# A change to a kernel

A Trainium2 kernel in raw Bass for eight cores. Each change is traced through the code before it is run; then its result is given, and at the end why.

## The inputs

From the reference program:

~~~python
kernel_name = 'mk_seq_postln_d1_jaxref_2048_64ac91'
~~~

The reference program's inputs, by name, type and shape, before any split over the cores:

~~~text
L0_attn_x: float32 [1, 8192, 2048]
L0_attn_Wq: float32 [2048, 2048]
L0_attn_Wk: float32 [2048, 2048]
L0_attn_Wv: float32 [2048, 2048]
L0_attn_Wo: float32 [2048, 2048]
L0_attn_dog_params: float32 [32, 7]
L0_attn_sinks: float32 [32]
L0_ffn_weight: float32 [2048, 2048]
L0_ffn_lora_A: float32 [8, 16, 2048]
L0_ffn_lora_B: float32 [8, 2048, 16]
L0_ffn_router_w: float32 [8, 2048]
~~~

## The kernel

This version passes the check below.

~~~python
import numpy as np
import contextlib
import collections
import concourse.bass as bass
import concourse.mybir as mybir
from concourse.bass_utils import run_bass_kernel_spmd
F32 = mybir.dt.float32
BF16 = mybir.dt.bfloat16
ALU = mybir.AluOpType
ACT = mybir.ActivationFunctionType
NCORES = 8
DM = 2048
TOWN = 1024
TALL = 1536
NPAIR = 16
NI = 16
BIG = 1.0e30
HUGE = 3.0e38
EPS = 1e-5
SCALE = 64 ** -0.5
SQ2 = float(np.sqrt(2.0))
GW = 768
ENGINE_SEM = {"T": "sT", "V": "sV", "S": "sS", "G": "sG"}
DMA_RING = {"Y": [f"dY{i}" for i in range(12)], "G": [f"dG{i}" for i in range(8)]}
ALL_SEMS = list(ENGINE_SEM.values()) + DMA_RING["Y"] + DMA_RING["G"]
class Plan:
    def __init__(self):
        self.queue = {e: [] for e in "TVSGY"}
        self.value = {s: 0 for s in ALL_SEMS}
        self.waited = {e: {} for e in "TVSGY"}
        self.turn = {"Y": 0, "G": 0}
    def put(self, eng, fn, after=(), mark=False, dma=False):
        after = [t for t in after if t is not None]
        signal = None
        if dma:
            ring = DMA_RING[eng]
            sem = ring[self.turn[eng] % len(ring)]
            self.turn[eng] += 1
            if self.value[sem]:
                after.append((sem, self.value[sem]))
            self.value[sem] += 16
            signal = (sem, 16)
        elif mark:
            sem = ENGINE_SEM[eng]
            self.value[sem] += 1
            signal = (sem, 1)
        waits = []
        for s, v in after:
            if eng == "T" and s == "sT":
                continue
            if self.waited[eng].get(s, 0) < v:
                self.waited[eng][s] = v
                waits.append((s, v))
        self.queue[eng].append((fn, waits, signal))
        return (signal[0], self.value[signal[0]]) if signal else None
    def emit(self, block, sems):
        def runner(items):
            def run(eng):
                for fn, waits, signal in items:
                    for s, v in waits:
                        eng.wait_ge(sems[s], v)
                    ins = fn(eng)
                    if signal is not None:
                        ins.then_inc(sems[signal[0]], signal[1])
            return run
        block.tensor(runner(self.queue["T"]))
        block.vector(runner(self.queue["V"]))
        block.scalar(runner(self.queue["S"]))
        block.gpsimd(runner(self.queue["G"]))
        block.sync(runner(self.queue["Y"]))
class Feed:
    def __init__(self):
        self.work = collections.deque()
        self.debt = 0.0
    def add(self, name, gen):
        self.work.append((name, gen))
    def one(self):
        try:
            self.debt -= next(self.work[0][1])
        except StopIteration:
            self.work.popleft()
    def run(self, cols):
        self.debt += cols
        while self.work and self.debt > 0:
            self.one()
        if not self.work:
            self.debt = 0.0
    def until(self, names):
        while any(name in names for name, _ in self.work):
            self.one()
    def drain(self):
        while self.work:
            self.one()
        self.debt = 0.0
def build_program(nc):
    x_in = nc.dram_tensor("xt", [3 * 128, NI * 512], F32, kind="ExternalInput")
    xr_in = nc.dram_tensor("xr", [TOWN, DM], F32, kind="ExternalInput")
    wq_in = nc.dram_tensor("wq", [NPAIR * 128, NI * 128], F32, kind="ExternalInput")
    wk_in = nc.dram_tensor("wk", [NPAIR * 128, NI * 128], F32, kind="ExternalInput")
    wv_in = nc.dram_tensor("wv", [8 * 128, NI * 256], F32, kind="ExternalInput")
    wo_in = nc.dram_tensor("wo", [4 * 128, NI * 512], F32, kind="ExternalInput")
    wt_in = nc.dram_tensor("wt", [4 * 128, NI * 512], F32, kind="ExternalInput")
    ar_in = nc.dram_tensor("ar", [128, NI * 136], F32, kind="ExternalInput")
    bt_in = nc.dram_tensor("bt", [128, DM], F32, kind="ExternalInput")
    dog_in = nc.dram_tensor("dog", [32, 8], F32, kind="ExternalInput")
    snk_in = nc.dram_tensor("snk", [128, 32], F32, kind="ExternalInput")
    cid_in = nc.dram_tensor("cid", [32, 4], F32, kind="ExternalInput")
    y_out = nc.dram_tensor("y", [TOWN, DM], F32, kind="ExternalOutput")
    g_dram = nc.dram_tensor("gscr", [2 * 32, GW], F32, kind="Internal")
    NB = 106400
    sb = nc.alloc_sbuf_tensor("sb", [128, NB], BF16)
    sf = sb.bitcast(F32)
    NF = NB // 2
    top = [0]
    def take(n):
        off = top[0]
        top[0] += (n + 15) // 16 * 16
        assert top[0] <= NB, top[0]
        return off
    XT = [take(8192) for _ in range(3)]
    AT = take(16384)
    WO0 = take(8192)
    LATE0 = top[0]
    WK, WQ = [0, 0], [0, 0]
    WK[0], WQ[0] = take(2048), take(2048)
    WK[1], WQ[1] = take(2048), take(2048)
    WV = [take(4096) for _ in range(2)]
    LATE1 = top[0]
    KT = [take(1536) for _ in range(2)]
    QT = [take(1024) for _ in range(2)]
    VS = [take(3072) for _ in range(2)]
    PB = [take(642) for _ in range(6)]
    PT = [[take(2560) for _ in range(2)] for _ in range(2)]
    BI = [[take(2 * 642) for _ in range(2)] for _ in range(2)]
    HB = [[take(2 * 512) for _ in range(2)] for _ in range(2)]
    SX = [take(2 * 642) for _ in range(4)]
    LATE2 = top[0]
    IDB = take(128)
    NSK = take(2 * 32)
    STA = [take(2 * 8) for _ in range(4)]
    LNS = [take(2 * 32) for _ in range(8)]
    DGP = SX[3]
    SETUP = PT[0][0]
    WO = [WO0] + XT
    R1 = [WV[0], WK[0], WV[1], WK[1]] + [LATE1 + 4096 * t for t in range(4)]
    WT = [LATE1 + 16384, WO0, XT[0], XT[1]]
    ART = LATE1 + 16384 + 8192
    BTT = ART + 2176
    YB = [BTT + 2048, BTT + 4096]
    SCX = [YB[1] + 2048 + 128 * k for k in range(4)]
    SCT = [SCX[3] + 128 + 128 * k for k in range(8)]
    RTS = [SCT[7] + 128 + 128 * k for k in range(2)]
    assert LATE0 + 16384 <= LATE1 and RTS[1] + 128 <= LATE2
    def b(off, *dims, row=0, rows=128):
        return bass.AP(sb, row * NB + off, [[NB, rows]] + [list(d) for d in dims])
    def f(off, *dims, row=0, rows=128):
        return bass.AP(sf, row * NF + off // 2, [[NF, rows]] + [list(d) for d in dims])
    ctx = contextlib.ExitStack()
    psP = [ctx.enter_context(nc.psum_tensor(f"psP{i}", [128, 512], F32)) for i in range(2)]
    psT = [ctx.enter_context(nc.psum_tensor(f"psT{i}", [128, 1024], BF16)) for i in range(2)]
    psS = [ctx.enter_context(nc.psum_tensor(f"psS{i}", [128, 1024], F32)) for i in range(2)]
    sems = {s: ctx.enter_context(nc.semaphore(s)) for s in ALL_SEMS}
    def p(t, off, *dims, row=0, rows=128):
        pitch = 512 if t is psP[0] or t is psP[1] else 1024
        return bass.AP(t, row * pitch + off, [[pitch, rows]] + [list(d) for d in dims])
    plan = Plan()
    put = plan.put
    def load_cast(dst, src, row0, cols, width, after=(), c0=0):
        return put("G", lambda g: g.dma_start(
            out=b(dst, [1, width]),
            in_=bass.AP(src, row0 * cols + c0, [[cols, 128], [1, width]])),
            after=after, dma=True)
    wk_tok, wq_tok, wv_tok = {}, {}, {}
    wk_done, wq_done, wv_done = {}, {}, {}
    x_tok = [[None] * 4 for _ in range(3)]
    def load_wk(pr):
        wk_tok[pr] = load_cast(WK[pr % 2], wk_in, pr * 128, NI * 128, 2048,
                               after=[wk_done.get(pr - 2)])
    def load_wq(pr):
        wq_tok[pr] = load_cast(WQ[pr % 2], wq_in, pr * 128, NI * 128, 2048,
                               after=[wq_done.get(pr - 2)])
    def load_wv(g):
        wv_tok[g] = load_cast(WV[g % 2], wv_in, g * 128, NI * 256, 4096,
                              after=[wv_done.get(g - 2)])
    def load_x(blk):
        for q in range(4):
            x_tok[blk][q] = load_cast(XT[blk] + q * 2048, x_in, blk * 128, NI * 512, 2048,
                                      c0=q * 2048)
    t_dog = put("Y", lambda y: y.dma_start(out=f(DGP, [1, 8], rows=32), in_=dog_in.ap()),
                dma=True)
    t_cid = put("Y", lambda y: y.dma_start(out=f(DGP + 16, [1, 4], rows=32), in_=cid_in.ap()),
                dma=True)
    t_snk = put("Y", lambda y: y.dma_start(out=f(NSK, [1, 32]), in_=snk_in.ap()), dma=True)
    load_wk(0)
    load_x(0)
    load_wv(0)
    load_x(1)
    load_wq(0)
    regs = {}
    def fill_zero(g):
        regs["zero"] = g.alloc_register("fillzero")
        return g.reg_mov(regs["zero"], 0.0)
    put("G", fill_zero)
    t_i0 = put("G", lambda g: g.memset(b(IDB, [1, 128]), 1.0), mark=True)
    t_id = put("G", lambda g: g.affine_select(
        b(IDB, [1, 128]), b(IDB, [1, 128]), [[-1, 128]], ALU.is_equal, regs["zero"],
        base=0, channel_multiplier=1), after=[t_i0], mark=True)
    DST, TA, TB, GG, GH = [SETUP + 2 * GW * k for k in range(5)]
    t_dst = put("G", lambda g: g.iota(f(DST, [1, GW], rows=32), [[-1, GW]], base=639,
                                      channel_multiplier=0,
                                      allow_small_or_imprecise_dtypes=True), mark=True)
    load_wk(1)
    load_x(2)
    load_wq(1)
    load_wv(1)
    def col(k, n=1, step=1):
        return f(DGP + 2 * k, [step, n], rows=32)
    def vop(fn, *after):
        return put("V", fn, after=after, mark=True)
    def sop(fn, *after):
        return put("S", fn, after=after, mark=True)
    t_neg = vop(lambda v: v.tensor_scalar_mul(f(NSK, [1, 32]), f(NSK, [1, 32]), -1.0), t_snk)
    z = col(1, 2, 3)
    mu = col(2, 2, 3)
    az, ez, dz, eq, lz, sp, ac, nb_, na1, ncc, flg = (
        col(12, 2), col(14, 2), col(16, 2), col(18, 2), col(20, 2), col(22, 2), col(24, 2),
        col(26, 2), col(28), col(29), col(30))
    t = vop(lambda v: v.tensor_scalar_mul(az, z, -1.0), t_dog)
    t = vop(lambda v: v.tensor_tensor(az, az, z, ALU.min), t)
    t = sop(lambda s: s.activation(ez, az, ACT.Exp), t)
    t = vop(lambda v: v.tensor_scalar_add(dz, ez, 1.0), t)
    tl = sop(lambda s: s.activation(lz, dz, ACT.Ln), t)
    t = vop(lambda v: v.tensor_scalar_add(dz, dz, -1.0), t, tl)
    t = vop(lambda v: v.tensor_single_scalar(eq, dz, 0.0, ALU.is_equal), t)
    t = vop(lambda v: v.tensor_tensor(dz, dz, eq, ALU.add), t)
    t = vop(lambda v: v.tensor_tensor(lz, lz, eq, ALU.add), t, tl)
    t = vop(lambda v: v.reciprocal(dz, dz), t)
    t = vop(lambda v: v.tensor_tensor(lz, lz, dz, ALU.mult), t)
    t = vop(lambda v: v.tensor_tensor(lz, lz, ez, ALU.mult), t)
    t = vop(lambda v: v.scalar_tensor_tensor(out=sp, in0=z, scalar=0.0, in1=lz,
                                             op0=ALU.max, op1=ALU.add), t)
    t = vop(lambda v: v.tensor_scalar_mul(sp, sp, SQ2), t)
    t = vop(lambda v: v.reciprocal(ac, sp), t)
    t_ab = vop(lambda v: v.scalar_tensor_tensor(out=nb_, in0=mu, scalar=-1.0, in1=ac,
                                                op0=ALU.mult, op1=ALU.mult), t)
    t_n1 = vop(lambda v: v.tensor_scalar_mul(na1, col(0), -1.0), t_dog)
    t_n2 = vop(lambda v: v.tensor_scalar_mul(ncc, col(6), -1.0), t_dog)
    t_fl = vop(lambda v: v.tensor_scalar(flg, col(8), 0.0, BIG, ALU.is_equal, ALU.mult), t_cid)
    def row(off, c0=0, n=GW):
        return f(off + 2 * c0, [1, n], rows=32)
    t1 = sop(lambda s: s.activation(row(TA), row(DST), ACT.Square, bias=col(26),
                                    scale=col(24)), t_dst, t_ab)
    t1 = sop(lambda s: s.activation(row(TA), row(TA), ACT.Exp, scale=-1.0), t1)
    t2 = sop(lambda s: s.activation(row(TB), row(DST), ACT.Square, bias=col(27),
                                    scale=col(25)), t_dst, t_ab)
    t2 = sop(lambda s: s.activation(row(TB), row(TB), ACT.Exp, scale=-1.0), t2)
    t = vop(lambda v: v.tensor_scalar(row(GG), row(TA), na1, ncc, ALU.mult, ALU.add),
            t1, t_n1, t_n2)
    t = vop(lambda v: v.scalar_tensor_tensor(out=row(GG), in0=row(TB), scalar=col(3),
                                             in1=row(GG), op0=ALU.mult, op1=ALU.add), t, t2)
    t = vop(lambda v: v.memset(row(GG, 0, 128), BIG), t)
    t = vop(lambda v: v.memset(row(GG, 640, GW - 640), BIG), t)
    t_gh = vop(lambda v: v.tensor_scalar(row(GH), row(GG), flg, None, ALU.add), t, t_fl)
    t_g = [put("Y", lambda y, k=k: y.dma_start(
        out=bass.AP(g_dram, k * 32 * GW, [[GW, 32], [1, GW]]), in_=row([GG, GH][k])),
        after=[t_gh], dma=True) for k in range(2)]
    t_pz = [vop(lambda v, k=k: v.memset(p(psS[k], 640, [1, 1]), 0.0)) for k in range(2)]
    bias_tok, halo_tok = {}, {}
    ttr_last, ttr_halo_last, sink_tok = {}, {}, {}
    def load_bias(pr):
        for hh in range(2):
            h = 2 * pr + hh
            sink_tok[pr, hh] = put("S", lambda s, h=h, pr=pr, hh=hh: s.activation(
                f(BI[pr % 2][hh] + 2 * 640, [1, 1]), f(NSK + 2 * h, [1, 1]), ACT.Copy),
                after=[t_neg, ttr_last.get(pr - 2)], mark=True)
            bias_tok[pr, hh] = put("Y", lambda y, h=h, pr=pr, hh=hh: y.dma_start(
                out=f(BI[pr % 2][hh], [1, 640]),
                in_=bass.AP(g_dram, h * GW, [[1, 128], [1, 640]])),
                after=[t_g[0], ttr_last.get(pr - 2)], dma=True)
            halo_tok[pr, hh] = put("Y", lambda y, h=h, pr=pr, hh=hh: y.dma_start(
                out=f(HB[pr % 2][hh], [1, 512]),
                in_=bass.AP(g_dram, (32 + h) * GW, [[1, 128], [1, 512]])),
                after=[t_g[1], ttr_halo_last.get(pr - 2)], dma=True)
    load_bias(0)
    banks = list(psP)
    bank_free = dict.fromkeys(range(2))
    bank_ready = collections.deque(range(2))
    def next_bank():
        k = bank_ready.popleft()
        return k, banks[k]
    def release(k, tok):
        bank_free[k] = tok
        bank_ready.append(k)
        return tok
    def bank_ap(bank, *dims, rows=128):
        tens, off = bank if isinstance(bank, tuple) else (bank, 0)
        return p(tens, off, *dims, rows=rows)
    k_tok, q_tok, v_tok = {}, {}, {}
    s_last, pv_last = {}, {}
    def k_group(pr, blk):
        k, bank = next_bank()
        for i in range(NI):
            tok = put("T", lambda t, i=i: t.matmul(
                bank_ap(bank, [1, 512]), b(WK[pr % 2] + i * 128, [1, 128]),
                b(XT[blk] + i * 512, [1, 512]), start=(i == 0), stop=(i == NI - 1)),
                after=[wk_tok[pr], x_tok[blk][i // 4], bank_free[k]], mark=(i == NI - 1))
            yield 512
        wk_done[pr] = tok
        k_tok[pr, blk] = release(k, put("S", lambda s: s.activation(
            b(KT[pr % 2] + blk * 512, [1, 512]), bank_ap(bank, [1, 512]), ACT.Copy),
            after=[tok, s_last.get(pr - 2)], mark=True))
    def q_group(pr, blk):
        k, bank = next_bank()
        for i in range(NI):
            tok = put("T", lambda t, i=i: t.matmul(
                bank_ap(bank, [1, 512]), b(WQ[pr % 2] + i * 128, [1, 128]),
                b(XT[blk + 1] + i * 512, [1, 512]), start=(i == 0), stop=(i == NI - 1)),
                after=[wq_tok[pr], x_tok[blk + 1][i // 4], bank_free[k]],
                mark=(i == NI - 1))
            yield 512
        wq_done[pr] = tok
        q_tok[pr, blk] = release(k, put("S", lambda s: s.activation(
            b(QT[pr % 2] + blk * 512 + 127, [128, 4], [-1, 128]),
            bank_ap(bank, [128, 4], [1, 128]), ACT.Copy,
            scale=-SCALE), after=[tok, s_last.get(pr - 2)], mark=True))
    def v_group(g, tile):
        k, bank = next_bank()
        blk, part = tile // 4, tile % 4
        for i in range(NI):
            tok = put("T", lambda t, i=i: t.matmul(
                bank_ap(bank, [1, 256]), b(XT[blk] + i * 512 + part * 128, [1, 128]),
                b(WV[g % 2] + i * 256, [1, 256]), start=(i == 0), stop=(i == NI - 1)),
                after=[wv_tok[g], x_tok[blk][i // 4], bank_free[k]], mark=(i == NI - 1))
            yield 256
        wv_done[g] = tok
        v_tok[g, tile] = release(k, put("S", lambda s: s.activation(
            b(VS[g % 2] + tile * 256, [1, 256]), bank_ap(bank, [1, 256]), ACT.Copy),
            after=[tok, pv_last.get(2 * g - 3)], mark=True))
    steps = [(pr, n, c) for pr in range(NPAIR) for n in range(2) for c in range(4)]
    s_tok, e_tok, norm_tok, tr_tok = {}, {}, {}, {}
    at_tok = {}
    def scores(u):
        pr, n, c = steps[u]
        tile = n * 4 + c
        for part in range(2):
            for hh in range(2):
                c0, w = ((0, 512), (512, 128))[part]
                s_tok[u, hh] = put("T", lambda t, hh=hh, c0=c0, w=w: t.matmul(
                    p(psS[hh], c0, [1, w]),
                    b(QT[pr % 2] + tile * 128, [1, 128], row=64 * hh, rows=64),
                    b(KT[pr % 2] + tile * 128 + c0, [1, w], row=64 * hh, rows=64),
                    start=True, stop=True, tile_position=(64 * hh, 0)),
                    after=[k_tok[pr, n], k_tok[pr, n + 1], q_tok[pr, n], t_pz[hh],
                           ttr_tok.get((u - 1, hh))], mark=(part == 1))
        s_last[pr] = s_tok[u, 1]
    def bias_min(u, hh):
        pr, n, c = steps[u]
        st = STA[u % 4]
        sx = SX[u % 2 * 2 + hh]
        halo = (4 - c) * 128 if n == 0 else 0
        first = None
        if halo:
            first = put("V", lambda v: v.tensor_tensor_reduce(
                out=f(sx, [1, halo]), in0=p(psS[hh], 0, [1, halo]),
                in1=f(HB[pr % 2][hh], [1, halo]), scale=1.0, scalar=HUGE,
                op0=ALU.add, op1=ALU.min, accum_out=f(st + 4 * hh, [1, 1])),
                after=[s_tok[u, hh], halo_tok[pr, hh], e_tok.get((u - 2, hh))], mark=True)
            ttr_halo_last[pr] = first
        init = f(st + 4 * hh, [1, 1]) if halo else HUGE
        ttr_last[pr] = ttr_tok[u, hh] = put("V", lambda v: v.tensor_tensor_reduce(
            out=f(sx + 2 * halo, [1, 641 - halo]), in0=p(psS[hh], halo, [1, 641 - halo]),
            in1=f(BI[pr % 2][hh] + 2 * halo, [1, 641 - halo]), scale=1.0, scalar=init,
            op0=ALU.add, op1=ALU.min, accum_out=f(st + 4 * hh + 2, [1, 1])),
            after=[s_tok[u, hh], bias_tok[pr, hh], sink_tok[pr, hh], first,
                   e_tok.get((u - 2, hh))], mark=True)
    ttr_tok = {}
    def exponent(u, hh):
        st = STA[u % 4]
        e_tok[u, hh] = put("S", lambda s: s.activation(
            b(PB[u % 3 * 2 + hh], [1, 641]), f(SX[u % 2 * 2 + hh], [1, 641]), ACT.Exp,
            bias=f(st + 4 * hh + 2, [1, 1]), scale=-1.0,
            accum_out=f(st + 8 + 2 * hh, [1, 1])),
            after=[ttr_tok[u, hh], tr_tok.get((u - 3, hh))], mark=True)
    def normalise(u):
        st = STA[u % 4]
        rec = put("V", lambda v: v.reciprocal(f(st + 12, [1, 2]), f(st + 8, [1, 2])),
                  after=[e_tok[u, 0], e_tok[u, 1]], mark=True)
        for hh in range(2):
            pb = PB[u % 3 * 2 + hh]
            norm_tok[u, hh] = put("V", lambda v, hh=hh, pb=pb: v.tensor_scalar_mul(
                b(pb, [1, 640]), b(pb, [1, 640]), f(st + 12 + 2 * hh, [1, 1])),
                after=[rec, e_tok[u, hh]], mark=True)
    def transpose(u, hh):
        for k in range(5):
            tr_tok[u, hh] = put("T", lambda t, k=k: t.transpose(
                p(psT[hh], k * 128, [1, 128]), b(PB[u % 3 * 2 + hh] + k * 128, [1, 128]),
                b(IDB, [1, 128])), after=[norm_tok[u, hh], psT_free[hh], t_id],
                mark=(k == 4))
    psT_free = [None, None]
    pt_tok = {}
    def unload(u, hh):
        pr, n, c = steps[u]
        dst = b(PT[n][hh] + c * 640, [1, 640])
        src = p(psT[hh], 0, [1, 640])
        after = [tr_tok[u, hh], pv_last.get((pr - 1, n))]
        if hh == 0:
            tok = put("V", lambda v: v.tensor_copy(dst, src), after=after, mark=True)
        else:
            tok = put("S", lambda s: s.activation(dst, src, ACT.Copy), after=after, mark=True)
        pt_tok[u, hh] = psT_free[hh] = tok
    def pv(pr, n):
        g = pr // 2
        u = pr * 8 + n * 4
        k, bank = next_bank()
        ready = [pt_tok[u + c, hh] for c in range(4) for hh in range(2)]
        for kb in (3, 4, 2, 5, 1, 6, 0, 7):
            c0, c1 = max(0, kb - 4), min(3, kb)
            for hh in range(2):
                tok = put("T", lambda t, hh=hh, kb=kb, c0=c0, c1=c1: t.matmul(
                    p(bank, c0 * 128, [1, (c1 - c0 + 1) * 128], row=64 * hh, rows=64),
                    b(VS[g % 2] + (n * 4 + kb) * 256 + ((2 * pr + hh) % 4) * 64, [1, 64]),
                    b(PT[n][hh] + c0 * 640 + (kb - c0) * 128, [512, c1 - c0 + 1], [1, 128]),
                    start=(kb == 3), stop=(kb == 7), tile_position=(0, 64 * hh)),
                    after=ready + [v_tok[g, n * 4 + kb], bank_free[k]], mark=(kb == 7))
        pv_last[pr, n] = tok
        if n == 1:
            pv_last[pr] = tok
        at_tok[pr, n] = release(k, put("V", lambda v: v.tensor_copy(
            b(AT + pr * 1024 + n * 512, [1, 512]), p(bank, 0, [1, 512])),
            after=[tok], mark=True))
    wo_tok, wt_tok = {}, {}
    wo_done = {}
    r_tok = {}
    ln_tok = {}
    stat_tok = {}
    def wo_mm(t, oc, i, k, bank, first, last):
        return put("T", lambda e: e.matmul(
            bank_ap(bank, [1, 512]), b(AT + i * 1024 + t * 128, [1, 128]),
            b(WO[oc] + i * 512, [1, 512]), start=first, stop=last),
            after=[wo_tok[oc], at_tok[i, t // 4], bank_free[k]], mark=last)
    def wo_group(t, oc, i0=0, i1=NI):
        k, bank = next_bank()
        for i in range(i0, i1):
            tok = wo_mm(t, oc, i, k, bank, i == i0, i == i1 - 1)
            yield 512
        wo_done[oc] = tok
        add_chunk(t, oc, k, bank, tok, 0, i1 == NI)
        if i1 == NI:
            left[t] -= 1
            if not left[t]:
                norm1(t)
    left = [4] * 8
    def add_chunk(t, oc, k, bank, tok, which, whole=True):
        rc = R1[t] + oc * 1024
        r = release(k, put("V", lambda v: v.tensor_tensor(
            f(rc, [1, 512]), bank_ap(bank, [1, 512]), f(rc, [1, 512]), ALU.add),
            after=[tok, r_tok[t]], mark=True))
        if not whole:
            r_tok[t] = r
            return
        stat_tok[t] = put("V", lambda v: v.bn_stats(
            f(LNS[t] + 12 * oc, [1, 6]), f(rc, [1, 512])), after=[r], mark=True)
    def ln_scales(t, which):
        ls = LNS[t]
        a = put("V", lambda v: v.bn_aggr(f(ls + 48, [1, 2]), f(ls, [1, 24])),
                after=[stat_tok[t]], mark=True)
        e = put("V", lambda v: v.tensor_scalar_add(f(ls + 52, [1, 1]), f(ls + 50, [1, 1]), EPS),
                after=[a], mark=True)
        l = put("S", lambda s: s.activation(f(ls + 54, [1, 1]), f(ls + 52, [1, 1]), ACT.Ln),
                after=[e], mark=True)
        return put("S", lambda s: s.activation(f(ls + 56, [1, 1]), f(ls + 54, [1, 1]), ACT.Exp,
                                               scale=-0.5), after=[l], mark=True)
    yb_tok, yb_free = {}, {0: None, 1: None}
    def norm1(t):
        ls = LNS[t]
        rs = ln_scales(t, 0)
        ln_tok[t] = r_tok[t] = put("V", lambda v: v.tensor_scalar(
            f(R1[t], [1, DM]), f(R1[t], [1, DM]), f(ls + 48, [1, 1]), f(ls + 56, [1, 1]),
            ALU.subtract, ALU.mult), after=[rs, stat_tok[t]], mark=True)
        if t in (4, 5):
            y_cast(t)
    def y_cast(t):
        yb_tok[t] = put("S", lambda s: s.activation(b(YB[t % 2], [1, DM]), f(R1[t], [1, DM]),
                                                    ACT.Copy),
                        after=[ln_tok[t], yb_free[t % 2], late_tok[0]], mark=True)
    yt_tok = {}
    def y_transpose(t, half):
        for k in range(8):
            tok = put("T", lambda e, k=k: e.transpose(
                p(psT[half], k * 128, [1, 128]), b(YB[t % 2] + (half * 8 + k) * 128, [1, 128]),
                b(IDB, [1, 128])), after=[yb_tok[t], psT_free[half], t_id], mark=(k == 7))
        yb_free[t % 2] = tok
        yt_tok[t] = psT_free[half] = put("S", lambda s: s.activation(
            b(AT + half * 8 * 1024 + t * 128, [1024, 8], [1, 128]),
            p(psT[half], 0, [128, 8], [1, 128]), ACT.Copy), after=[tok], mark=True)
        if half == 1 and t + 2 in ln_tok:
            y_cast(t + 2)
    scx_tok, scx_free = {}, dict.fromkeys(range(4))
    sct_tok = {}
    rt_tok = {}
    def router(t):
        k, bank = next_bank()
        for i in range(NI):
            tok = put("T", lambda e, i=i: e.matmul(
                bank_ap(bank, [1, 136]), b(AT + i * 1024 + t * 128, [1, 128]),
                b(ART + i * 136, [1, 136]), start=(i == 0), stop=(i == NI - 1)),
                after=[art_tok[0], yt_tok[t], bank_free[k]], mark=(i == NI - 1))
        rs = RTS[t % 2]
        tens, off = bank if isinstance(bank, tuple) else (bank, 0)
        lg, mx, rep, mr, ex, wd = (f(rs + 16 * j, [1, 8]) for j in range(6))
        nm, dn = f(rs + 96, [1, 1]), f(rs + 98, [1, 1])
        w1 = vop(lambda v: v.tensor_copy(lg, p(tens, off, [1, 8])), tok, scx_tok.get(t - 2))
        w2 = vop(lambda v: v.max(out=mx, in_=lg), w1)
        w3 = vop(lambda v: v.tensor_copy(f(rs + 32, [1, 2]), f(rs + 16, [1, 2])), w2, t_rep[t % 2])
        w4 = vop(lambda v: v.tensor_scalar_mul(nm, f(rs + 16, [1, 1]), -1.0), w2)
        w5 = vop(lambda v: v.match_replace(out=mr, in_to_replace=rep, in_values=lg,
                                           imm_value=-HUGE), w3)
        e1 = sop(lambda s: s.activation(ex, lg, ACT.Exp, bias=nm), w4)
        w6 = vop(lambda v: v.tensor_single_scalar(mr, mr, -HUGE, ALU.is_equal), w5)
        w7 = vop(lambda v: v.tensor_tensor_reduce(
            out=wd, in0=mr, in1=ex, scale=1.0, scalar=0.0, op0=ALU.mult, op1=ALU.add,
            accum_out=dn), w6, e1)
        w8 = vop(lambda v: v.reciprocal(dn, dn), w7)
        w9 = vop(lambda v: v.tensor_scalar(wd, wd, dn, 2.0, ALU.mult, ALU.mult), w8)
        scx_tok[t] = release(k, vop(lambda v: v.tensor_tensor(
            b(SCX[t % 4], [16, 8], [1, 16]), p(tens, off + 8, [16, 8], [1, 16]),
            f(rs + 80, [1, 8], [0, 16]), ALU.mult), w9, scx_free[t % 4]))
    def scx_transpose(t):
        tok = put("T", lambda e: e.transpose(
            p(psT[t % 2], 0, [1, 128]), b(SCX[t % 4], [1, 128]), b(IDB, [1, 128])),
            after=[scx_tok[t], psT_free[t % 2], t_id], mark=True)
        scx_free[t % 4] = tok
        sct_tok[t] = psT_free[t % 2] = put("S", lambda s: s.activation(
            b(SCT[t], [1, 128]), p(psT[t % 2], 0, [1, 128]), ACT.Copy), after=[tok], mark=True)
    def ffn_main(t, oc):
        k, bank = next_bank()
        for i in range(NI):
            put("T", lambda e, i=i: e.matmul(
                bank_ap(bank, [1, 512]), b(AT + i * 1024 + t * 128, [1, 128]),
                b(WT[oc] + i * 512, [1, 512]), start=(i == 0), stop=False),
                after=[wt_tok[oc], yt_tok[t], bank_free[k]])
        return k, bank
    def ffn_low(t, oc, k, bank):
        tok = put("T", lambda e: e.matmul(
            bank_ap(bank, [1, 512]), b(SCT[t], [1, 128]), b(BTT + oc * 512, [1, 512]),
            start=False, stop=True), after=[sct_tok[t], btt_tok[0]], mark=True)
        add_chunk(t, oc, k, bank, tok, 1)
        if oc == 3:
            norm2(t)
    out_tok = []
    def norm2(t):
        ls = LNS[t]
        rs = ln_scales(t, 1)
        for half in range(2):
            tok = put("V", lambda v, half=half: v.tensor_scalar(
                f(R1[t] + half * 2048, [1, 1024]), f(R1[t] + half * 2048, [1, 1024]),
                f(ls + 48, [1, 1]), f(ls + 56, [1, 1]), ALU.subtract, ALU.mult),
                after=[rs, stat_tok[t]], mark=True)
            out_tok.append(put("Y", lambda y, half=half: y.dma_start(
                out=bass.AP(y_out, t * 128 * DM + half * 1024, [[DM, 128], [1, 1024]]),
                in_=f(R1[t] + half * 2048, [1, 1024])), after=[tok], dma=True))
    feed = Feed()
    def k_or_q(kind, pr, blk):
        feed.add((kind, pr, blk), (k_group if kind == "k" else q_group)(pr, blk))
    def v_tiles(g, tiles):
        for tl in tiles:
            feed.add(("v", g, tl), v_group(g, tl))
    late_tok = [None]
    art_tok, btt_tok = [None], [None]
    t_rep = [None, None]
    def load_r(t, eng, after):
        r_tok[t] = put(eng, lambda e: e.dma_start(
            out=f(R1[t], [1, DM]),
            in_=bass.AP(xr_in, t * 128 * DM, [[DM, 128], [1, DM]])), after=after, dma=True)
    def load_wo(oc, after=()):
        wo_tok[oc] = load_cast(WO[oc], wo_in, oc * 128, NI * 512, 8192, after=after)
    k_or_q("k", 0, 0)
    v_tiles(0, range(4))
    k_or_q("k", 0, 1)
    k_or_q("q", 0, 0)
    feed.drain()
    def window_work(pr):
        if pr == 0:
            v_tiles(0, range(4, 8))
            k_or_q("k", 1, 0)
            k_or_q("k", 1, 1)
        k_or_q("k", pr, 2)
        k_or_q("q", pr, 1)
        if pr % 2 == 0:
            v_tiles(pr // 2, range(8, 12) if pr == 0 else range(6, 12))
        if pr + 1 < NPAIR:
            if pr:
                k_or_q("k", pr + 1, 0)
                k_or_q("k", pr + 1, 1)
            k_or_q("q", pr + 1, 0)
        if pr % 2 == 1 and pr // 2 + 1 < 8:
            v_tiles(pr // 2 + 1, range(6))
        if pr == 15:
            for t, oc in EARLY:
                feed.add(("w", t, oc), wo_group(t, oc, 0, NI - 1))
    EARLY = [(0, 0), (1, 0), (2, 0), (0, 1)]
    LATER = [(3, 0), (1, 1), (2, 1), (3, 1)]
    pending_pv = collections.deque()
    def pv_due(u):
        if pending_pv and u >= pending_pv[0][0]:
            _, pr, n = pending_pv.popleft()
            feed.until([("v", pr // 2, tl) for tl in range(4 * n, 4 * n + 8)])
            pv(pr, n)
            if pr == 15 and n == 0:
                for (t, oc), (t2, oc2) in zip(LATER, EARLY):
                    feed.add(("w", t, oc), wo_group(t, oc))
                    feed.add(("w", t2, oc2), wo_group(t2, oc2, NI - 1, NI))
                for oc in (2, 3):
                    for t in range(4):
                        feed.add(("w", t, oc), wo_group(t, oc))
    U = len(steps) - 1
    for u, (pr, n, c) in enumerate(steps):
        if n == 0 and c == 0:
            feed.until([("k", pr, 0), ("k", pr, 1), ("q", pr, 0)])
            window_work(pr)
            quota = (73728 if pr == 0 else 65536) / 8
        if n == 1 and c == 0:
            feed.until([("k", pr, 2), ("q", pr, 1)])
            if pr + 2 < NPAIR:
                load_wk(pr + 2)
                load_wq(pr + 2)
            if pr == 14:
                load_r(1, "G", [wk_done[14], wq_done[14]])
            if pr == 15:
                load_r(3, "G", [wk_done[15], wq_done[15]])
                load_wo(3, [wk_done[15], wq_done[15], wv_done[7]])
        scores(u)
        bias_min(u, 0)
        bias_min(u, 1)
        feed.run(quota * 0.25)
        exponent(u, 0)
        if u > 1:
            transpose(u - 2, 0)
            transpose(u - 2, 1)
            unload(u - 2, 0)
        feed.run(quota * 0.25)
        if u > 1:
            unload(u - 2, 1)
        exponent(u, 1)
        if u:
            normalise(u - 1)
        if c == 3:
            pending_pv.append((u + 3, pr, n))
        pv_due(u)
        feed.run(quota * 0.5)
        if n == 0 and c == 0 and pr + 1 < NPAIR:
            load_bias(pr + 1)
        if n == 1 and c == 3:
            if pr % 2 == 0 and pr // 2 + 2 < 8:
                load_wv(pr // 2 + 2)
            if pr == 2:
                load_wo(0)
            if pr == 12:
                load_r(0, "G", [wv_done[6]])
            if pr == 14:
                feed.until([("k", 15, 0), ("k", 15, 1), ("q", 15, 0)])
                load_wo(1, [wk_done[15], wv_done[7]])
                load_r(2, "G", [wv_done[7]])
                load_wo(2, [wq_done[15], wv_done[7]])
    normalise(U)
    for u in (U - 1, U):
        for hh in range(2):
            transpose(u, hh)
            unload(u, hh)
        feed.run(4096 if u < U else 8192)
    pv_due(U + 3)
    late = [pv_last[15], at_tok[15, 1], e_tok[U, 0], e_tok[U, 1]]
    for t in range(4, 8):
        load_r(t, "Y", late)
    wt_tok[0] = load_cast(WT[0], wt_in, 0, NI * 512, 8192, after=late)
    art_tok[0] = load_cast(ART, ar_in, 0, NI * 136, NI * 136, after=late)
    btt_tok[0] = load_cast(BTT, bt_in, 0, DM, DM, after=late)
    late_tok[0] = at_tok[15, 1]
    for k in range(2):
        t_rep[k] = vop(lambda v, k=k: v.memset(f(RTS[k] + 32, [1, 8]), HUGE), *late)
    for i in range(4):
        banks.append((psS[i // 2], 512 * (i % 2)))
        release(2 + i, ttr_tok[U, i // 2])
    feed.drain()
    y_cast(0)
    y_cast(1)
    idx = 0
    for oc in range(4):
        for t in range(4, 8):
            for w in wo_group(t, oc):
                pass
            idx += 1
            if 3 <= idx < 11:
                y_transpose((idx - 3) // 2, (idx - 3) % 2)
        if oc < 3:
            wt_tok[oc + 1] = load_cast(WT[oc + 1], wt_in, (oc + 1) * 128, NI * 512, 8192,
                                       after=[wo_done[oc]])
    for t in range(4):
        router(t)
    held = []
    for t in range(4):
        held.append((t, 0) + ffn_main(t, 0))
        scx_transpose(t)
    for h in held:
        ffn_low(*h)
    idx = 0
    for oc in range(1, 4):
        for t in range(4):
            ffn_low(t, oc, *ffn_main(t, oc))
            idx += 1
            if idx <= 8:
                y_transpose(4 + (idx - 1) // 2, (idx - 1) % 2)
            if idx in (8, 9, 10, 11):
                router(4 + idx - 8)
            if idx in (9, 10, 11, 12):
                scx_transpose(4 + idx - 9)
    for t in range(4, 8):
        for oc in range(4):
            ffn_low(t, oc, *ffn_main(t, oc))
    def finish_all(y):
        ins = None
        for s in DMA_RING["Y"]:
            if plan.value[s]:
                ins = y.wait_ge(sems[s], plan.value[s])
        return ins
    put("Y", finish_all, after=out_tok)
    with nc.Block() as block:
        plan.emit(block, sems)
    ctx.close()
    return nc
def kernel(L0_attn_x, L0_attn_Wq, L0_attn_Wk, L0_attn_Wv, L0_attn_Wo,
           L0_attn_dog_params, L0_attn_sinks, L0_ffn_weight, L0_ffn_lora_A,
           L0_ffn_lora_B, L0_ffn_router_w):
    f32 = np.float32
    x = np.asarray(L0_attn_x, dtype=f32).reshape(8192, DM)
    def cols(w, width):
        w = np.asarray(w, dtype=f32)
        n = w.shape[1] // width
        return np.ascontiguousarray(
            w.reshape(NI, 128, n, width).transpose(2, 1, 0, 3).reshape(n * 128, NI * width))
    wq = cols(L0_attn_Wq, 128)
    wk = cols(L0_attn_Wk, 128)
    wv = cols(L0_attn_Wv, 256)
    wo = cols(L0_attn_Wo, 512)
    wt = cols(np.asarray(L0_ffn_weight, dtype=f32).T, 512)
    at = np.asarray(L0_ffn_lora_A, dtype=f32).reshape(128, DM).T
    rw = np.asarray(L0_ffn_router_w, dtype=f32).T
    ar = cols(np.concatenate([rw, at], axis=1), 136)
    bt = np.ascontiguousarray(
        np.transpose(np.asarray(L0_ffn_lora_B, dtype=f32), (0, 2, 1)).reshape(128, DM))
    dog = np.zeros((32, 8), f32)
    dog[:, :7] = np.asarray(L0_attn_dog_params, dtype=f32)
    snk = np.ascontiguousarray(np.broadcast_to(
        np.asarray(L0_attn_sinks, dtype=f32).reshape(1, 32), (128, 32)))
    nc = bass.Bass("TRN2", target_bir_lowering=False)
    build_program(nc)
    mybir.codegen_inst_isa_subclasses(nc)
    def flip(a):
        return np.ascontiguousarray(a.reshape(-1, 128, DM)[:, ::-1]).reshape(-1, DM)
    in_maps = []
    for c in range(NCORES):
        own = x[c * TOWN:(c + 1) * TOWN]
        halo = x[c * TOWN - 512:c * TOWN] if c else np.zeros((512, DM), f32)
        xs = np.concatenate([halo, own], axis=0)
        xt = xs.reshape(3, 512, NI, 128).transpose(0, 3, 2, 1).reshape(3 * 128, NI * 512)
        in_maps.append({
            "xt": np.ascontiguousarray(xt), "xr": flip(own),
            "wq": wq, "wk": wk, "wv": wv, "wo": wo, "wt": wt, "ar": ar, "bt": bt,
            "dog": dog, "snk": snk, "cid": np.full((32, 4), float(c), f32),
        })
    res = run_bass_kernel_spmd(nc, in_maps, core_ids=list(range(NCORES)))
    y = np.concatenate([flip(r["y"]) for r in res.results], axis=0)
    return y.reshape(1, 8192, DM)
~~~

## The check

Each version is built for the chip and then run in the instruction-level simulator with its race detector on. The run must end, and the outputs must be finite and agree with the reference within bounds. A version can fail by a data race, a semaphore race, a deadlock, NaN or inf, wrong values, a read of memory that it has not written, or a refusal by the build. The simulator fills memory that was never written with NaN and refuses most reads of bytes that still belong to an earlier tile.

## Change 1, to the kernel above

~~~diff
--- before.py
+++ after.py
@@ -29,7 +29,7 @@
         self.value = {s: 0 for s in ALL_SEMS}
         self.waited = {e: {} for e in "TVSGY"}
         self.turn = {"Y": 0, "G": 0}
-    def put(self, eng, fn, after=(), mark=False, dma=False):
+    def put(self, eng, fn, after=(), mark=False, dma=False, own=None):
         after = [t for t in after if t is not None]
         signal = None
         if dma:
@@ -44,7 +44,7 @@
             sem = ENGINE_SEM[eng]
             self.value[sem] += 1
             signal = (sem, 1)
-        waits = []
+        waits = [own] if own else []
         for s, v in after:
             if eng == "T" and s == "sT":
                 continue
@@ -156,12 +156,13 @@
     def f(off, *dims, row=0, rows=128):
         return bass.AP(sf, row * NF + off // 2, [[NF, rows]] + [list(d) for d in dims])
     ctx = contextlib.ExitStack()
-    psP = [ctx.enter_context(nc.psum_tensor(f"psP{i}", [128, 512], F32)) for i in range(2)]
+    psP = [ctx.enter_context(nc.psum_tensor(f"psP{i}", [128, 512], F32)) for i in range(3)]
     psT = [ctx.enter_context(nc.psum_tensor(f"psT{i}", [128, 1024], BF16)) for i in range(2)]
-    psS = [ctx.enter_context(nc.psum_tensor(f"psS{i}", [128, 1024], F32)) for i in range(2)]
+    psS = ctx.enter_context(nc.psum_tensor("psS", [128, 1536], F32))
+    HEAD = (0, 768)
     sems = {s: ctx.enter_context(nc.semaphore(s)) for s in ALL_SEMS}
     def p(t, off, *dims, row=0, rows=128):
-        pitch = 512 if t is psP[0] or t is psP[1] else 1024
+        pitch = 1536 if t is psS else 1024 if t is psT[0] or t is psT[1] else 512
         return bass.AP(t, row * pitch + off, [[pitch, rows]] + [list(d) for d in dims])
     plan = Plan()
     put = plan.put
@@ -264,7 +265,7 @@
     t_g = [put("Y", lambda y, k=k: y.dma_start(
         out=bass.AP(g_dram, k * 32 * GW, [[GW, 32], [1, GW]]), in_=row([GG, GH][k])),
         after=[t_gh], dma=True) for k in range(2)]
-    t_pz = [vop(lambda v, k=k: v.memset(p(psS[k], 640, [1, 1]), 0.0)) for k in range(2)]
+    t_pz = [vop(lambda v, k=k: v.memset(p(psS, HEAD[k] + 640, [1, 1]), 0.0)) for k in range(2)]
     bias_tok, halo_tok = {}, {}
     ttr_last, ttr_halo_last, sink_tok = {}, {}, {}
     def load_bias(pr):
@@ -283,8 +284,8 @@
                 after=[t_g[1], ttr_halo_last.get(pr - 2)], dma=True)
     load_bias(0)
     banks = list(psP)
-    bank_free = dict.fromkeys(range(2))
-    bank_ready = collections.deque(range(2))
+    bank_free = dict.fromkeys(range(3))
+    bank_ready = collections.deque(range(3))
     def next_bank():
         k = bank_ready.popleft()
         return k, banks[k]
@@ -342,17 +343,20 @@
     def scores(u):
         pr, n, c = steps[u]
         tile = n * 4 + c
-        for part in range(2):
-            for hh in range(2):
-                c0, w = ((0, 512), (512, 128))[part]
-                s_tok[u, hh] = put("T", lambda t, hh=hh, c0=c0, w=w: t.matmul(
-                    p(psS[hh], c0, [1, w]),
-                    b(QT[pr % 2] + tile * 128, [1, 128], row=64 * hh, rows=64),
-                    b(KT[pr % 2] + tile * 128 + c0, [1, w], row=64 * hh, rows=64),
-                    start=True, stop=True, tile_position=(64 * hh, 0)),
-                    after=[k_tok[pr, n], k_tok[pr, n + 1], q_tok[pr, n], t_pz[hh],
-                           ttr_tok.get((u - 1, hh))], mark=(part == 1))
-        s_last[pr] = s_tok[u, 1]
+        shared = None
+        for hh, c0, w in ((0, 0, 512), (1, 0, 256), (1, 256, 384), (0, 512, 128)):
+            tok = put("T", lambda t, hh=hh, c0=c0, w=w: t.matmul(
+                p(psS, HEAD[hh] + c0, [1, w]),
+                b(QT[pr % 2] + tile * 128, [1, 128], row=64 * hh, rows=64),
+                b(KT[pr % 2] + tile * 128 + c0, [1, w], row=64 * hh, rows=64),
+                start=True, stop=True, tile_position=(64 * hh, 0)),
+                after=[k_tok[pr, n], k_tok[pr, n + 1], q_tok[pr, n], t_pz[0], t_pz[1],
+                       ttr_tok.get((u - 1, 0)), ttr_tok.get((u - 1, 1))],
+                mark=(w < 300), own=shared if w == 128 else None)
+            if w == 256:
+                shared = tok
+        s_tok[u] = tok
+        s_last[pr] = tok
     def bias_min(u, hh):
         pr, n, c = steps[u]
         st = STA[u % 4]
@@ -361,17 +365,17 @@
         first = None
         if halo:
             first = put("V", lambda v: v.tensor_tensor_reduce(
-                out=f(sx, [1, halo]), in0=p(psS[hh], 0, [1, halo]),
+                out=f(sx, [1, halo]), in0=p(psS, HEAD[hh], [1, halo]),
                 in1=f(HB[pr % 2][hh], [1, halo]), scale=1.0, scalar=HUGE,
                 op0=ALU.add, op1=ALU.min, accum_out=f(st + 4 * hh, [1, 1])),
-                after=[s_tok[u, hh], halo_tok[pr, hh], e_tok.get((u - 2, hh))], mark=True)
+                after=[s_tok[u], halo_tok[pr, hh], e_tok.get((u - 2, hh))], mark=True)
             ttr_halo_last[pr] = first
         init = f(st + 4 * hh, [1, 1]) if halo else HUGE
         ttr_last[pr] = ttr_tok[u, hh] = put("V", lambda v: v.tensor_tensor_reduce(
-            out=f(sx + 2 * halo, [1, 641 - halo]), in0=p(psS[hh], halo, [1, 641 - halo]),
+            out=f(sx + 2 * halo, [1, 641 - halo]), in0=p(psS, HEAD[hh] + halo, [1, 641 - halo]),
             in1=f(BI[pr % 2][hh] + 2 * halo, [1, 641 - halo]), scale=1.0, scalar=init,
             op0=ALU.add, op1=ALU.min, accum_out=f(st + 4 * hh + 2, [1, 1])),
-            after=[s_tok[u, hh], bias_tok[pr, hh], sink_tok[pr, hh], first,
+            after=[s_tok[u], bias_tok[pr, hh], sink_tok[pr, hh], first,
                    e_tok.get((u - 2, hh))], mark=True)
     ttr_tok = {}
     def exponent(u, hh):
@@ -586,14 +590,16 @@
             k_or_q("k", 1, 1)
         k_or_q("k", pr, 2)
         k_or_q("q", pr, 1)
-        if pr % 2 == 0:
-            v_tiles(pr // 2, range(8, 12) if pr == 0 else range(6, 12))
+        if pr and pr % 2 == 0:
+            v_tiles(pr // 2, range(6, 8))
         if pr + 1 < NPAIR:
             if pr:
                 k_or_q("k", pr + 1, 0)
                 k_or_q("k", pr + 1, 1)
             k_or_q("q", pr + 1, 0)
-        if pr % 2 == 1 and pr // 2 + 1 < 8:
+        if pr % 2 == 0:
+            v_tiles(pr // 2, range(8, 12))
+        elif pr // 2 + 1 < 8:
             v_tiles(pr // 2 + 1, range(6))
         if pr == 15:
             for t, oc in EARLY:
@@ -650,17 +656,19 @@
         feed.run(quota * 0.5)
         if n == 0 and c == 0 and pr + 1 < NPAIR:
             load_bias(pr + 1)
+        if n == 0 and c == 2 and pr % 2 == 1:
+            if pr // 2 + 2 < 8:
+                load_wv(pr // 2 + 2)
+            if pr == 13:
+                load_r(0, "G", [wv_done[6]])
+            if pr == 15:
+                load_r(2, "G", [wv_done[7]])
         if n == 1 and c == 3:
-            if pr % 2 == 0 and pr // 2 + 2 < 8:
-                load_wv(pr // 2 + 2)
             if pr == 2:
                 load_wo(0)
-            if pr == 12:
-                load_r(0, "G", [wv_done[6]])
             if pr == 14:
                 feed.until([("k", 15, 0), ("k", 15, 1), ("q", 15, 0)])
                 load_wo(1, [wk_done[15], wv_done[7]])
-                load_r(2, "G", [wv_done[7]])
                 load_wo(2, [wq_done[15], wv_done[7]])
     normalise(U)
     for u in (U - 1, U):
@@ -678,9 +686,9 @@
     late_tok[0] = at_tok[15, 1]
     for k in range(2):
         t_rep[k] = vop(lambda v, k=k: v.memset(f(RTS[k] + 32, [1, 8]), HUGE), *late)
-    for i in range(4):
-        banks.append((psS[i // 2], 512 * (i % 2)))
-        release(2 + i, ttr_tok[U, i // 2])
+    for i in range(3):
+        banks.append((psS, 512 * i))
+        release(3 + i, ttr_tok[U, 1])
     feed.drain()
     y_cast(0)
     y_cast(1)
@@ -700,6 +708,7 @@
     held = []
     for t in range(4):
         held.append((t, 0) + ffn_main(t, 0))
+    for t in range(4):
         scx_transpose(t)
     for h in held:
         ffn_low(*h)
@@ -712,11 +721,13 @@
                 y_transpose(4 + (idx - 1) // 2, (idx - 1) % 2)
             if idx in (8, 9, 10, 11):
                 router(4 + idx - 8)
-            if idx in (9, 10, 11, 12):
-                scx_transpose(4 + idx - 9)
+            if idx in (11, 12):
+                scx_transpose(4 + idx - 11)
     for t in range(4, 8):
         for oc in range(4):
             ffn_low(t, oc, *ffn_main(t, oc))
+            if t == 4 and oc < 2:
+                scx_transpose(6 + oc)
     def finish_all(y):
         ins = None
         for s in DMA_RING["Y"]:
~~~

### Trace

1. Hunks in order.
 - `put` gains `own`, a wait placed ahead of the filtered ones.
 - `psP` goes to 3 tensors. `psS` becomes one [128, 1536] fp32 tensor with `HEAD = (0, 768)`, and `p` gets new pitches.
 - `t_pz` zeroes columns 640 and 1408.
 - `bank_free`/`bank_ready` cover 3 banks.
 - `scores` issues four matmuls, one shared `s_tok[u]`, and an own-engine wait on `sT`.
 - `bias_min` reads at `HEAD[hh]`.
 - `window_work` moves V tiles 8–11 behind `q(pr+1,0)`.
 - `load_wv`, `load_r(0)` and `load_r(2)` move to odd pairs, n=0, c=2.
 - The late banks are 3 slices of `psS`, indices 3–5.
 - `scx_transpose` calls move after the held mains, to idx 11–12, and into t=4.

2. PSUM space in bytes per partition: psP 3×2048 = 6144, psT 2×(1024×2) = 4096, psS 1536×4 = 6144. The sum is 16384, exactly the 8 banks of 2 KiB. All earlier tensors are whole banks, so psS starts on a bank edge. In `p`, psS gets 1536, psT 1024, and psP[0..2] fall to 512, all correct.

3. Does any score matmul cross a bank? Head 0: columns 0–511 (bank 0 of psS) and 512–639 (bank 1). Head 1: 768+0..255 = 768–1023 (bank 1) and 1024–1407 (bank 2). None crosses. K columns covered for head 1 are 256+384 = 640, for head 0 512+128 = 640. Head 1's data begins at 768, so column 640 is never overwritten, and neither is 1408, beyond 1407.

4. Bank 1 now takes writes from row tile 0 and row tile 64. The Trainium skill's PSUM page says two TensorE writes from different row tiles into one bank × quadrant collide, so software must separate them. The writers are (1,0,256) and (0,512,128). `mark=(w < 300)` marks both; `shared = tok` is set at w=256, and `own=shared if w == 128` emits `wait_ge(sT, v)` before the last matmul. `waits = [own] if own else []` bypasses the `eng == "T" and s == "sT"` skip. If the 256 matmul is the 17th mark, the last waits for 17 and raises 18; the waited increment precedes it on the queue, so no self-deadlock. `(1,256,384)` in between goes to bank 2.

5. Can step u+1's (1,0,256) meet step u's (0,512,128)? It waits on `ttr_tok` of both heads of u, and those Vector reads waited on `s_tok[u]`, the last matmul's increment. Ordered. At u=0 the first touch waits on both `t_pz`, which now matters because one bank belongs to two heads.

6. `start=True` clears written bits for the whole of bank 1. Each score matmul is a complete group with nothing added later, and only bits are cleared, never data. Head 1's columns 768–1023 and the zero at 640 survive head 0's flag.

7. `s_tok[u]` must cover the unmarked (0,0,512) and (1,256,384). The TensorE page says matmuls start and end in program order, so the last one's increment stands for all four. `s_last[pr] = tok` likewise covers every QT/KT read. Vector reads of head 0 in banks 0–1 cannot collide with head 1's writes, since `bias_min(u,0)` waits for the common token.

8. Halo reads: c=0, n=0 has halo 512: head 1 reads 768–1279, then 1280–1408 (129 values). For n=1, halo 0: 768–1408. All inside 1536 and all written.

9. Bank rotation: three in the main loop, at most one open feed generator plus `pv`. `pv` calls `p(bank, ...)` with a plain tensor; the last `pv_due(U + 3)` precedes `banks.append`. Late indices 3–5 match append positions 3–5. `release(3 + i, ttr_tok[U, 1])` covers head 0 as well, whose reduction is earlier on the Vector count. Total 6, as before; the held loop takes 4.

10. V feed order. For pr=0: v4–7, k(1,0), k(1,1), k(0,2), q(0,1), q(1,0), v8–11. Does `load_wv(2)` at pr=1, n=0, c=2 (u=10) overwrite WV[0] before v(0,11) reads it? `pending_pv` for (0,1) was queued with 7+3 = 10, and `pv_due(10)` runs `feed.until` on tiles 4–11 earlier in that same step. So `wv_done[0]` is the final token. Middle case, pr=5: u=42, pair (4,1) due 39+3 = 42, same closure for g=2. Last load: pr=11 loads g=7, first used in window 13. Every g≥2 is loaded two windows before its first use.

11. `load_r(0)` at pr=13, u=106: `pv(12,1)` is due at 103+3 = 106, so g=6 is finished before WV[0] becomes R1[0]. `load_r(2)` at u=122: `pv(14,1)` due 119+3 = 122 finishes g=7 first.

12. Is `r_tok[2]` needed before u=122? EARLY (2,0) lies behind k(15,2) and q(15,1) (16384 columns) and two groups of 7680. Its `add_chunk` needs 16384+23040 = 39424 columns, while three steps give at most 24576; the `until` calls up to then stop at earlier entries. No missing key. `r_tok[0]` (pr 13) and `r_tok[1]` (pr 14) are already there.

13. `load_wo(1)` and `load_wo(2)` at u=119 overwrite XT[0] and XT[1] while v(7,8..11) may be unissued. Those tiles have `blk = tile // 4` = 2, so they read XT[2]. Window 14 orders v6, v7 before k(15,0), and the `until` on q(15,0) forces tiles 0–7 out; `wv_done[7]` then covers them. XT[2] is replaced by `load_wo(3)` at u=124, after `until` k(15,2), q(15,1), behind which v8–11 already stand.

14. VS reuse: v(g) copies wait on `pv_last.get(2g-3)`. g=2 starts in window 3, u=24, while pv(1,1) was issued at 18. Present.

15. Late transposes: `scx_transpose(4)` and `(5)` at idx 11 and 12 follow routers 4 (idx 8) and 5 (idx 9). 6 and 7 come in t=4, before `ffn_low(6,0)`; `ffn_low(4,0)` and `ffn_low(5,0)` have their tokens. SCX[t%4] for routers 4–7 waits on `scx_free` from transposes 0–3, issued before. psT sharing is chained through `psT_free`.

16. Deadlock: every wait, `own` included, names a token from an earlier `put`, so issue order is a valid order for all queues. The moved Pool DMAs wait only for matmuls already issued and for earlier Pool DMAs on their ring semaphore.

17. No fault follows from the steps. The riskiest access is the shared middle bank of psS, written from two row tiles; `own=shared if w == 128 else None` together with the waits on both `ttr_tok` closes it. The forecast is a pass.

Verdict before the run: it passes the check (chance of passing: 90 in 100).

### Result

The version passed the check.

## Why change 1 passed

A near version failed with a data race:

~~~text
PsumBankConflict: PSUM bank conflict (core 0): PE WRITE(psS) and the earlier PE WRITE(psS) both use PSUM bank 6, partitions 0-31, and nothing orders them: the earlier instruction is PE instruction #114 and engine PE is only synchronized with PE instructions through #112. PSUM collision: two Tensor Engine matmuls from different row tiles (stationary operands at SBUF partitions 64 and 0, tiling mode 64x128) write the same PSUM bank quadrant (partitions 0-127 and 0-127) without ordering. The PE array runs different row tiles of one tiling mode concurrently; on trn2 this is NRT error 1004 (PSUM_COLLISION) at 4 or more fp32 columns per matmul and silently wrong sums at 1-2 columns.
[cut]
~~~

From that version to this one (the hunks that bear on the fault; one other is left out):

~~~diff
--- before.py
+++ after.py
@@ -30,5 +30,5 @@
         self.waited = {e: {} for e in "TVSGY"}
         self.turn = {"Y": 0, "G": 0}
-    def put(self, eng, fn, after=(), mark=False, dma=False):
+    def put(self, eng, fn, after=(), mark=False, dma=False, own=None):
         after = [t for t in after if t is not None]
         signal = None
@@ -45,5 +45,5 @@
             self.value[sem] += 1
             signal = (sem, 1)
-        waits = []
+        waits = [own] if own else []
         for s, v in after:
             if eng == "T" and s == "sT":
@@ -344,6 +344,6 @@
         pr, n, c = steps[u]
         tile = n * 4 + c
-        for hh, c0, w, last in ((0, 0, 512, False), (1, 0, 256, False),
-                                (1, 256, 384, False), (0, 512, 128, True)):
+        shared = None
+        for hh, c0, w in ((0, 0, 512), (1, 0, 256), (1, 256, 384), (0, 512, 128)):
             tok = put("T", lambda t, hh=hh, c0=c0, w=w: t.matmul(
                 p(psS, HEAD[hh] + c0, [1, w]),
@@ -352,5 +352,8 @@
                 start=True, stop=True, tile_position=(64 * hh, 0)),
                 after=[k_tok[pr, n], k_tok[pr, n + 1], q_tok[pr, n], t_pz[0], t_pz[1],
-                       ttr_tok.get((u - 1, 0)), ttr_tok.get((u - 1, 1))], mark=last)
+                       ttr_tok.get((u - 1, 0)), ttr_tok.get((u - 1, 1))],
+                mark=(w < 300), own=shared if w == 128 else None)
+            if w == 256:
+                shared = tok
         s_tok[u] = tok
         s_last[pr] = tok
~~~

The easiest place to break is the middle bank of `psS`, bank 6. `HEAD = (0, 768)` puts head 0's columns 512 to 639 and head 1's columns 768 to 1023 there, and the two heads run in row tiles 0 and 64. The Trainium skill's PSUM page leaves it to software to keep different row tiles off one bank. Queue order does not do that, and `if eng == "T" and s == "sT"` drops every ordinary own-engine wait.

The version holds because `mark=(w < 300)` makes the 256-column matmul raise `sT`, and `own=shared if w == 128 else None` makes the 128-column matmul wait for that value through `waits = [own] if own else []`. Between steps, the waits on both `ttr_tok` entries order the bank.

The near version marked only the last matmul and had no `own`. Its message names two PE writes to bank 6 with stationary operands at partitions 64 and 0, likely the 256-column and 128-column matmuls. The original kernel gave each head its own two-bank `psS[hh]`, so no bank served score matmuls of two row tiles.

The trace in hindsight. The forecast was right. Step 4 decided it: it found both row tiles in the middle bank and closed the hazard with the `own` wait. Step 5 closed the same bank across steps. One clause of step 13 has an order reversed: `v(7,8..11)` stand ahead of `k(15,2)` and `q(15,1)` in the feed, not behind them, which is why the `until` at u = 124 leaves none of them unissued; the step's conclusion stands. The recounts agree: 16384 bytes of PSUM; the V weight loads at u = 10 and 42 fall in the same step as the due `pv`; 39424 columns are needed against 24576 fed before `load_r(2)`. The pass settles for the simulator the bank ordering, the reuse of `WV` and the token order. A run on the chip is not run.

To carry over. When a PSUM repacking puts outputs of matmuls from different row tiles of one tiling mode into one bank quadrant, find between those matmuls an explicit drain or a semaphore wait that the wait filter does not drop, and a wait that covers both readers before the next round writes the bank.
